# A change to a kernel

A Trainium2 kernel in raw Bass. Each change is traced through the code before it is run; then its result is given, and at the end why.

## The inputs

From the reference program:

~~~python
kernel_name = 'mk_gps_d2_gnn_r32_20c6ea'
~~~

The reference program's inputs, by name, type and shape:

~~~text
x: float32 [3125, 256]
src: int32 [50000]
dst: int32 [50000]
L0_gnn_W1l: float32 [256, 256]
L0_gnn_b1l: float32 [256]
L0_gnn_W1r: float32 [256, 256]
L0_gnn_W2l: float32 [256, 256]
L0_gnn_b2l: float32 [256]
L0_gnn_W2r: float32 [256, 256]
L0_gnn_W3l: float32 [256, 256]
L0_gnn_b3l: float32 [256]
L0_gnn_W3r: float32 [256, 256]
L0_mix_Wqkv: float32 [256, 768]
L0_mix_Wout: float32 [256, 256]
L0_mix_gamma: float32 [256]
L0_ffn_attention_mask: float32 [8, 1, 1, 128]
L0_ffn_wr: float32 [256, 1]
L0_ffn_br: float32 [1]
L0_ffn_w1: float32 [256, 1024]
L0_ffn_b1: float32 [1024]
L0_ffn_w2: float32 [1024, 256]
L0_ffn_b2: float32 [256]
L1_gnn_W: float32 [256, 256]
L1_gnn_att_src: float32 [4, 64]
L1_gnn_att_dst: float32 [4, 64]
L1_gnn_bias: float32 [256]
L1_mix_w_qkv: float32 [256, 768]
L1_mix_b_qkv: float32 [768]
L1_mix_kln_g: float32 [32]
L1_mix_kln_b: float32 [32]
L1_mix_vln_g: float32 [32]
L1_mix_vln_b: float32 [32]
L1_mix_w1: float32 [256, 256]
L1_mix_b1: float32 [256]
L1_mix_w2: float32 [256, 256]
L1_mix_b2: float32 [256]
L1_ffn_sW1: float32 [256, 256]
L1_ffn_sb1: float32 [256]
L1_ffn_sW2: float32 [256, 128]
L1_ffn_sb2: float32 [128]
L1_ffn_sW3: float32 [128, 256]
L1_ffn_sb3: float32 [256]
L1_ffn_eW1: float32 [4, 256, 128]
L1_ffn_eb1: float32 [4, 128]
L1_ffn_eW2: float32 [4, 128, 64]
L1_ffn_eb2: float32 [4, 64]
L1_ffn_eW3: float32 [4, 64, 256]
L1_ffn_eb3: float32 [4, 256]
L1_ffn_gW: float32 [256, 4]
L1_ffn_gb: float32 [4]
~~~

## The kernel

This version passes the check below. Parts that the changes do not touch are left out, as marked.

~~~python
from contextlib import ExitStack
import concourse.bass as bass
from concourse import mybir
F32 = mybir.dt.float32
I32 = mybir.dt.int32
BF16 = mybir.dt.bfloat16
ALU = mybir.AluOpType
ACT = mybir.ActivationFunctionType
AX = mybir.AxisListType
N, D, E = 3125, 256, 50000
P = 125
NB = N // P
# ... lines 13 to 15 left out
U = 4
NG = -(-NT // U)
# ... lines 18 to 24 left out
TB = 4
TOK = TB * P
CHOSEN = max(1, N // 2) - 1
ds = bass.ds
def build(nc, I, out):
    with ExitStack() as ctx:
        def sb(name, shape, dt=F32):
            return ctx.enter_context(nc.sbuf_tensor(name, shape, dt))
        def sem(name):
            return ctx.enter_context(nc.semaphore(name))
        bigk = sb("bigk", [128, NB * D])
        bigv = sb("bigv", [128, NB * D])
# ... lines 37 to 43 left out
        eps = sb("eps", [128, 1])
        ones = sb("ones", [1, P])
# ... lines 46 to 51 left out
        rT = sb("rT", [128, 2, KC * 128])
        st6 = sb("st6", [128, NB, 6])
        mv = sb("mv", [128, NB, 3])
# ... lines 55 to 71 left out
        x1s = sb("x1s", [P, D])
        xls = sb("xls", [P, D])
        lst = sb("lst", [P, 2, 10])
# ... lines 75 to 92 left out
        PS = ctx.enter_context(nc.psum_tensor("PS", [128, 8, 512], F32))
        B = [PS[:, k, :] for k in range(8)]
        psH, psHM, psO = B[1:4]
        psQK, psV = B[4], B[5]
# ... lines 97 to 102 left out
        k_all, v_all, x1_all, q_all = by_block
        xin, h = q_all, x1_all
        xlT = bigk[:, 0:KC * N].rearrange("p (c n) -> p c n", c=KC)
        def blk(t, b):
            return t[:, ds(b, 1), :].rearrange("p a d -> p (a d)")
# ... lines 108 to 110 left out
        junk = bigv[0:P, N:2 * N]
        junk2 = bigv[0:P, 2 * N:2 * N + P]
# ... lines 113 to 127 left out
        Wkv = part(wA, at, KC, 2 * D)
# ... lines 129 to 134 left out
        gbk = bigv[0:P, 0:4 * D].rearrange("p (a d) -> p a d", a=2)
        kvn = bigv[0:P, 1024:1536]
        sq = bigv[0:P, 1536:2048]
        hs = bigv[0:P, 2048:2048 + D + 8]
        gbias = bigv[0:P, 2320:2320 + D]
# ... lines 140 to 146 stand in the diff
        wself = bigv[0:P, 5280:5280 + 4 * NB].rearrange("p (b h) -> p b h", b=NB)
        ss = bigv[0:P, 5380:5412]
        mx4 = bigv[0:P, 5412:5416]
        kx = bigv[0:4, 5416:5417]
        dg4 = bigv[0:4, 5420:5424]
        bmean = bigv[0:1, 5424:5440]
        gbr = bigv[0:1, 5440:5444]
        gl, gx, gr2, ga, gp = [bigv[0:P, 5444 + k * 4 * NB:5444 + (k + 1) * 4 * NB].rearrange("p (b h) -> p b h", b=NB) for k in range(5)]
        g1 = bigv[0:P, 5944:5944 + NB].rearrange("p (b h) -> p b h", b=NB)
# ... lines 156 to 163 left out
        sW1, sW2, sW3 = take(KC, D), take(KC, 128), take(1, D)
        eW1, eW2, eW3 = take(4, KC, 128), take(4, 64), take(4, D)
        gW, sb1, sb2, eb1, eb2 = take(KC, 4), take(KC), take(1), take(4), take(4)
        gT = bigq[:, 0:KC * TOK].rearrange("p (m n) -> p m n", m=KC)
        ffh = [bigq[:, k * TOK:(k + 1) * TOK] for k in range(11)]
# ... lines 169 to 174 left out
        wst = bigv[:, 3200:3200 + 6 * KC * D].rearrange("p (m c d) -> p m c d", m=6, c=KC)
# ... lines 176 to 205 left out
        s_gat = sem("s_gat")
# ... lines 207 to 225 left out
        s_w5 = sem("s_w5")
        s_w6 = sem("s_w6")
        s_a8 = sem("s_a8")
        s_x2 = sem("s_x2")
        s_x2sd = sem("s_x2sd")
        s_x2T = sem("s_x2T")
        s_x2Te = sem("s_x2Te")
        s_hkv = sem("s_hkv")
        s_hs = sem("s_hs")
# ... lines 235 to 240 stand in the diff
        s_pv = sem("s_pv")
        s_kvd = sem("s_kvd")
        s_k4 = sem("s_k4")
        s_k4p = sem("s_k4p")
# ... lines 245 to 255 left out
        s_m = sem("s_m")
        s_msd = sem("s_msd")
        s_mxT = sem("s_mxT")
        s_mxTe = sem("s_mxTe")
        s_mg = sem("s_mg")
        s_mge = sem("s_mge")
        s_gx = sem("s_gx")
        s_gxe = sem("s_gxe")
        s_e1 = sem("s_e1")
# ... lines 265 to 270 stand in the diff
        s_qx = sem("s_qx")
        s_km = sem("s_km")
        s_kmT = sem("s_kmT")
        s_kmB = sem("s_kmB")
# ... lines 275 to 296 left out
        def group_range(eng, b):
            return [eng.value_load(qrun[0:1, k, ds(b, 1)], min_val=k, max_val=NB * NG) for k in range(2)]
        def layer(eng, body):
            body(0, True, False, False)
            body(1, True, True, False)
            with eng.Fori(2, NB) as b:
                body(b, True, True, True)
            body(NB, False, True, True)
# ... lines 305 to 310 stand in the diff
                begin(b)
                with eng.If(q1 > q0):
                    with eng.Fori(q0, q1) as q:
                        step(b, q, b, q + 1)
                step(b, q1, None if last else b + 1, q1)
                end(b)
            with eng.Fori(0, NB - 1) as b:
                body(b, False)
            body(NB - 1, True)
        def ring(q, u):
            return ds(q % RG * U + u, 1)
        @block.sync
        def _(sp):
            sp.wait_ge(s_pad, 2)
            for a, e in enumerate((I["src"], I["dst"])):
# ... lines 326 to 328 left out
            for g in range(5):
                sp.dma_start(xin[0:P, 5 * g:5 * g + 5, :], I["x"].rearrange("(b p) d -> p b d", p=P)[:, 5 * g:5 * g + 5, :]).then_inc(s_x[g], 16)
            for k in range(3):
                sp.dma_start(wst[:, k, :, :], I[f"L0_gnn_W{k+1}l"].rearrange("(c p) d -> p c d", p=128)).then_inc(s_w, 16)
                sp.dma_start(wst[:, 3 + k, :, :], I[f"L0_gnn_W{k+1}r"].rearrange("(c p) d -> p c d", p=128)).then_inc(s_w, 16)
                sp.dma_start(bl[:, k, :], I[f"L0_gnn_b{k+1}l"].rearrange("(a d) -> a d", a=1)).then_inc(s_w, 16)
            sp.dma_start(Wqkv[:, :, :], I["L0_mix_Wqkv"].rearrange("(c p) d -> p c d", p=128)).then_inc(s_mixw, 16)
            sp.dma_start(Wout[:, :, :], I["L0_mix_Wout"].rearrange("(c p) d -> p c d", p=128)).then_inc(s_mixw, 16)
            sp.dma_start(gamma[:, :], I["L0_mix_gamma"].rearrange("(a d) -> a d", a=1).broadcast_to((P, D))).then_inc(s_mixw, 16)
            sp.dma_start(wr[:, :], I["L0_ffn_wr"].rearrange("(c p) o -> p (c o)", p=128), allow_slow_non_contiguous=True).then_inc(s_mixw, 16)
            sp.dma_start(br[:, :], I["L0_ffn_br"].rearrange("(a d) -> a d", a=1).broadcast_to((P, 1))).then_inc(s_mixw, 16)
            sp.dma_start(w1[:, :, :], I["L0_ffn_w1"].rearrange("(c p) d -> p c d", p=128)).then_inc(s_fw, 16)
            sp.dma_start(w2[:, :, :], I["L0_ffn_w2"].rearrange("(c p) d -> p c d", p=128)).then_inc(s_fw, 16)
            sp.dma_start(b1c[:, :], I["L0_ffn_b1"].rearrange("(c p) -> p c", p=128), allow_slow_non_contiguous=True).then_inc(s_fw, 16)
            sp.dma_start(b2r[:, :], I["L0_ffn_b2"].rearrange("(a d) -> a d", a=1)).then_inc(s_fw, 16)
# ... lines 344 to 346 left out
            for L in L4:
# ... lines 348 to 354 left out
                def results(b):
                    if L < 2:
# ... lines 357 to 359 left out
                        sp.sem_inc(s_hfree, 1)
                    else:
                        sp.wait_ge(s_ln, b * 12 + 1)
                        sp.dma_start(xs[:, :], I["x"][ds(b * P, P), :]).then_inc(s_xs, 16)
                own_rows(0)
                with sp.Fori(0, NB - 1) as b:
# ... lines 366 to 368 left out
            row = lambda t: t.rearrange("(a d) -> a d", a=1)
            sp.wait_ge(s_rw, NB)
            sp.wait_ge(s_a8, 1)
            sp.dma_start(Wg[:, :, 0:D], I["L1_gnn_W"].rearrange("(c p) d -> p c d", p=128)).then_inc(s_w4, 16)
            for a, w in enumerate((I["L1_gnn_att_src"], I["L1_gnn_att_dst"])):
# ... lines 374 to 376 left out
            wq = I["L1_mix_w_qkv"].rearrange("(c p) (h t e) -> c t p h e", p=128, t=3, e=32)
            for c in range(KC):
                for t in range(3):
                    to = Wq[:, c, :] if t == 0 else Wkv[:, c, (t - 1) * D:t * D]
                    sp.dma_start(to.rearrange("p (h e) -> p h e", h=8), wq[c, t]).then_inc(s_w4, 16)
            sp.dma_start(m1[:, :, :], I["L1_mix_w1"].rearrange("(c p) d -> p c d", p=128)).then_inc(s_w4, 16)
            sp.dma_start(m2[:, :, :], I["L1_mix_w2"].rearrange("(c p) d -> p c d", p=128)).then_inc(s_w4, 16)
            sp.dma_start(b1m[:, :], I["L1_mix_b1"].rearrange("(c p) -> p c", p=128), allow_slow_non_contiguous=True).then_inc(s_w4, 16)
            sp.wait_ge(s_rank, 4 * NB)
            for a, n in enumerate(("g", "b")):
                for k, t in enumerate(("kln", "vln")):
                    sp.dma_start(gbk[:, a, k * D:(k + 1) * D].rearrange("p (h e) -> p h e", h=8),
                                 I[f"L1_mix_{t}_{n}"].rearrange("(a b e) -> a b e", a=1, b=1).broadcast_to((P, 8, 32))).then_inc(s_w5, 16)
            bs = I["L1_mix_b_qkv"].rearrange("(a h t e) -> t a h e", a=1, t=3, e=32)
            for t in range(3):
                to = bq if t == 0 else bkv[:, (t - 1) * D:t * D]
# ... lines 393 to 400 stand in the diff
            sp.dma_start(sW2, I["L1_ffn_sW2"].rearrange("(c p) d -> p c d", p=128)).then_inc(s_w6, 16)
            sp.dma_start(sW3[:, 0, :], I["L1_ffn_sW3"]).then_inc(s_w6, 16)
            for k in range(4):
                sp.dma_start(eW1[:, k, :, :], I["L1_ffn_eW1"][k].rearrange("(c p) d -> p c d", p=128)).then_inc(s_w6, 16)
            sp.dma_start(eW2, I["L1_ffn_eW2"].rearrange("k p d -> p k d")).then_inc(s_w6, 16)
            sp.dma_start(eW3[0:64, :, :], I["L1_ffn_eW3"].rearrange("k p d -> p k d")).then_inc(s_w6, 16)
            sp.dma_start(gW, I["L1_ffn_gW"].rearrange("(c p) d -> p c d", p=128), allow_slow_non_contiguous=True).then_inc(s_w6, 16)
            sp.dma_start(sb1, I["L1_ffn_sb1"].rearrange("(c p) -> p c", p=128), allow_slow_non_contiguous=True).then_inc(s_w6, 16)
            sp.dma_start(sb2, I["L1_ffn_sb2"].rearrange("(p c) -> p c", c=1), allow_slow_non_contiguous=True).then_inc(s_w6, 16)
            sp.dma_start(eb1, I["L1_ffn_eb1"].rearrange("k p -> p k"), allow_slow_non_contiguous=True).then_inc(s_w6, 16)
            sp.dma_start(eb2[0:64, :], I["L1_ffn_eb2"].rearrange("k p -> p k"), allow_slow_non_contiguous=True).then_inc(s_w6, 16)
            with sp.Fori(0, NB) as b:
                sp.wait_ge(s_hs, b + 1)
                sp.dma_start(gtab[ds(b * P, P), :], hs[:, 0:GW]).then_inc(s_gst, 16)
                sp.wait_ge(s_gst, (b + 1) * 16)
                sp.sem_inc(s_hfree, 1)
            sp.wait_ge(s_gst, NB * 16)
            with sp.Fori(0, NB) as b:
# ... lines 419 to 425 stand in the diff
        def _(pool):
            pool.memset(ident[:, :], 1.0).then_inc(s_id, 1)
            pool.memset(G[:, :, D:GW], 1.0).then_inc(s_id, 1)
            pool.memset(idx[:, :], 0).then_inc(s_id, 1)
            pool.iota(bigv[:, 0:N].bitcast(I32), pattern=[[1, N]], base=0, channel_multiplier=0).then_inc(s_id, 1)
# ... lines 431 to 433 left out
            pool.memset(ones[:, :], 1.0).then_inc(s_id, 1)
            pool.memset(eps[:, :], EPS).then_inc(s_id, 1)
# ... lines 436 to 447 left out
            pool.affine_select(out=triu[:, :], in_=triu[:, :], compare_op=ALU.is_gt, fill=0.0,
                               base=0, pattern=[[1, P]], channel_multiplier=-1).then_inc(s_id, 1)
            pool.wait_ge(s_qe, 2)
            for L in range(4):
# ... lines 452 to 458 stand in the diff
                if L == 0:
                    pool.wait_ge(s_tab0, 5 * 16)
                elif L == 3:
                    pool.wait_ge(s_gst, NB * 16)
                else:
                    pool.wait_ge(s_sto, L * NB * 16)
                groups = pool.value_load(qrun[0:1, 1, NB - 1:NB], min_val=1, max_val=NB * NG)
                def gathers(q, slot):
                    pool.tensor_copy(idxc[:, slot:slot + U], idx[:, ds(q % NG * U, U)]).then_inc(s_ic[L], 1)
                    pool.wait_ge(s_ic[L], q + 1)
                    pool.wait_ge(s_free[L], q + 1)
                    for u in range(U):
                        if not isinstance(q, int):
                            pool.wait_ge(s_gath[L][u], q * 16)
                            pool.sem_inc(s_landed[L], 1)
# ... lines 474 to 476 left out
                with pool.Fori(1, groups, RG) as q:
                    for k in range(RG):
                        gathers(q + k, (k + 1) % RG * U)
                for u in range(LAG):
                    pool.wait_ge(s_gath[L][u], ((groups + (RG - 2)) // RG * RG + 1) * 16)
                    pool.sem_inc(s_landed[L], 1)
                pool.sem_inc(s_gdone, 1)
        @block.vector
        def _(dve):
# ... lines 486 to 488 left out
            dve.tensor_copy(iota[:, :], bigv[:, 0:N].bitcast(I32)).then_inc(s_cnt, 1)
# ... lines 490 to 668 left out
            for i in range(NB):
                dve.tensor_tensor_reduce(junk[:, P * i:P * i + P], wrow[:, P * i:P * i + P], ident[0:P, 0:P], 1.0, 0.0, ALU.mult, ALU.add, wcol[:, i:i + 1]).then_inc(s_wc, 1)
            dve.wait_ge(s_wc, NB + 1)
            for i in range(NB):
                lo, hi = P * i, P * i + P
                if i:
                    dve.wait_ge(s_rank, 4 * i - 1)
                    dve.tensor_scalar(junk[:, 0:lo], wrow[:, 0:lo], wcol[:, i:i + 1], 0.0, ALU.is_ge, ALU.add, accum_out=cnt[:, i, 0:1]).then_inc(s_rank, 1)
                if i < NB - 1:
                    dve.tensor_scalar(junk[:, hi:N], wrow[:, hi:N], wcol[:, i:i + 1], 0.0, ALU.is_gt, ALU.add, accum_out=cnt[:, i, 1:2]).then_inc(s_rank, 1)
                dve.scalar_tensor_tensor(out=junk[:, lo:hi], in0=wrow[:, lo:hi], scalar=wcol[:, i:i + 1], in1=tril[:, :], op0=ALU.is_ge, op1=ALU.mult, accum_out=cnt[:, i, 2:3]).then_inc(s_rank, 1)
                dve.scalar_tensor_tensor(out=junk2, in0=wrow[:, lo:hi], scalar=wcol[:, i:i + 1], in1=triu[:, :], op0=ALU.is_gt, op1=ALU.mult, accum_out=cnt[:, i, 3:4]).then_inc(s_rank, 1)
            nr = 4 * NB - 2
            dve.wait_ge(s_rank, nr)
            dve.tensor_reduce(sel[:, :], cnt[:, :, :], AX.X, ALU.add).then_inc(s_rank, 1)
# ... lines 684 to 686 left out
            for k, (to, bank) in enumerate(((WgT, 0), (WqT, 2))):
                dve.tensor_copy(to, B[bank][:, :].rearrange("p (c o) -> p c o", c=KC)).then_inc(s_pv, 1)
            groups = lambda t, n: t.rearrange("p (g e) -> p g e", g=n)
            dve.wait_ge(s_w5, 12 * 16)
            for k, (t, mean, n) in enumerate(((Wkv.rearrange("p c d -> p (c d)"), cmean, 32), (bkv, bmean, 16))):
                dve.tensor_reduce(mean, groups(t, n), AX.X, ALU.add).then_inc(s_pv, 1)
                dve.wait_ge(s_pv, 3 + 3 * k)
                dve.tensor_scalar(mean, mean, 1.0 / 32, None, ALU.mult).then_inc(s_pv, 1)
                dve.wait_ge(s_pv, 4 + 3 * k)
                dve.tensor_tensor(groups(t, n), groups(t, n), mean.rearrange("p (g e) -> p g e", e=1).broadcast_to((t.shape[0], n, 32)), ALU.subtract).then_inc(s_pv, 1)
            dve.wait_ge(s_pt, 3)
            dve.tensor_copy(Wg[:, :, D:D + 8], B[4][:, 0:16].rearrange("p (c h) -> p c h", c=KC)).then_inc(s_pv, 1)
# ... lines 699 to 706 stand in the diff
                dve.wait_ge(s_x2, n + 2)
                dve.nop(nofuse=True)
                dve.bn_aggr(lst[:, 0, 6:8], lst[:, 0, 0:6]).then_inc(s_x2, 1)
# ... lines 710 to 725 stand in the diff
            dve.tensor_reduce(mx4, asd[:, :, 0:4].rearrange("p b h -> p h b"), AX.X, ALU.max).then_inc(s_k4, 1)
            dve.wait_ge(s_k4p, 1)
            dve.tensor_copy(WqpT, B[0][:, :].rearrange("p (c o) -> p c o", c=KC)).then_inc(s_k4, 1)
            dve.tensor_copy(bqp, B[5][:, 0:KC]).then_inc(s_k4, 1)
            dve.wait_ge(s_k4, 4)
            for c in range(KC):
                dve.tensor_tensor(WqpT[:, c, c * 128:c * 128 + 128], WqpT[:, c, c * 128:c * 128 + 128], ident[:, :], ALU.add).then_inc(s_k4, 1)
            dve.wait_ge(s_k4p, 2)
            dve.tensor_reduce(kx, B[7][0:4, 0:P], AX.X, ALU.max).then_inc(s_k4, 1)
            dve.wait_ge(s_k4, 8)
            dve.tensor_scalar(dg4, ident[0:4, 0:4], kx, None, ALU.mult).then_inc(s_k4, 1)
            dve.wait_ge(s_k4p, 3)
            dve.tensor_copy(Wpp, B[2][:, :].rearrange("p (c o) -> p c o", c=KC)).then_inc(s_k4, 1)
            dve.tensor_tensor(bpp, B[5][:, 4:4 + KC], b1m, ALU.add).then_inc(s_k4, 1)
# ... lines 740 to 743 left out
            dve.tensor_tensor(top, asd[:, :, 4:8], mx4.rearrange("p (b h) -> p b h", b=1).broadcast_to((P, NB, 4)), ALU.add).then_inc(s_k4, 1)
            dve.tensor_copy(tab8[:, :, 0:4], asd[:, :, 4:8]).then_inc(s_k4, 1)
            dve.tensor_tensor(wself, asd[:, :, 0:4], asd[:, :, 4:8], ALU.add).then_inc(s_k4, 1)
            dve.wait_ge(s_k4, 13)
            dve.scalar_tensor_tensor(out=top, in0=top, scalar=0.2, in1=top, op0=ALU.mult, op1=ALU.max).then_inc(s_k4, 1)
            dve.wait_ge(s_k4, 15)
            dve.scalar_tensor_tensor(out=wself, in0=wself, scalar=0.2, in1=wself, op0=ALU.mult, op1=ALU.max).then_inc(s_k4, 1)
            dve.wait_ge(s_k4, 17)
            dve.tensor_tensor(wself, wself, top, ALU.subtract).then_inc(s_k4, 1)
            dve.tensor_copy(identh[:, :], ident[:, :]).then_inc(s_k4, 1)
            for k in range(3):
                dve.tensor_copy(tabh[:, k, :, :], tab8 if k == 0 else tabr).then_inc(s_k4, 1)
                if k < 2:
                    dve.wait_ge(s_k4, 20 + 2 * k)
                    dve.tensor_tensor(tabr, tab8 if k == 0 else tabr, tabh[:, k, :, :], ALU.subtract).then_inc(s_k4, 1)
# ... lines 759 to 776 left out
            def weights(b, q, nb, nq):
# ... lines 778 to 782 left out
                X = PS[:, ds(4 + n % 2, 1), 0:8 * U].rearrange("p a (u h) -> p (a u) h", u=U)
                dve.wait_ge(s_landed[3], q * U + U)
                dve.wait_ge(s_psx, n + 1)
                dve.tensor_tensor(ez[:, :, :], X[:, :, 0:4], G[:, rows4, D:GW], ALU.add).then_inc(s_z, 1)
                dve.wait_ge(s_z, n * 5 + 1)
                dve.scalar_tensor_tensor(out=ez[:, :, :], in0=ez[:, :, :], scalar=0.2, in1=ez[:, :, :], op0=ALU.mult, op1=ALU.max).then_inc(s_z, 1)
                dve.wait_ge(s_z, n * 5 + 2)
                dve.tensor_tensor(ez[:, :, :], ez[:, :, :], X[:, :, 4:8], ALU.subtract).then_inc(s_z, 1)
                dve.wait_ge(s_z, n * 5 + 3)
                dve.tensor_scalar(ez[:, :, :], ez[:, :, :], 0.0, None, ALU.min).then_inc(s_z, 1)
                for u in range(U):
                    dve.wait_ge(s_mm[3], n * U + u + 1)
                    dve.tensor_scalar(oh[:, u, :], iota[:, ds(b * P, P)], dstf[:, ds(q % NG * U + u, 1)], None, ALU.is_equal).then_inc(s_oh[3], 1)
                dve.wait_ge(s_ew, n + 2)
                dve.tensor_tensor(w[:, :, 0:D].rearrange("p u (h f) -> p u h f", h=4), G[:, rows4, 0:D].rearrange("p u (h f) -> p u h f", h=4),
                                  w[:, :, D:GW].rearrange("p u (h f) -> p u h f", f=1).broadcast_to((128, U, 4, 64)), ALU.mult).then_inc(s_z, 1)
            heads4 = lambda t: t.rearrange("p (h f) -> p h f", h=4)
            wide4 = lambda t: t.rearrange("p (h f) -> p h f", f=1).broadcast_to((P, 4, 64))
            def finish(b):
                n = b * 7 + 11
                ws = blk(wself, b)
                S = PS[0:P, ds(b % 2, 1), :].rearrange("p a n -> p (a n)")
                dve.wait_ge(s_hin, (3 * NB + b + 1) * 16)
                dve.tensor_tensor(heads4(ty[:, :]), heads4(st[0:P, 0, :]), wide4(ws), ALU.mult).then_inc(s_gat, 1)
                dve.wait_ge(s_sum, 3 * NB + b + 1)
                dve.tensor_tensor(rs8[:, 0:4], S[:, D:GW], ws, ALU.add).then_inc(s_gat, 1)
                dve.wait_ge(s_gat, n + 2)
                dve.reciprocal(rs8[:, 4:8], rs8[:, 0:4]).then_inc(s_gat, 1)
                dve.tensor_tensor(ty[:, :], ty[:, :], S[:, 0:D], ALU.add).then_inc(s_gat, 1)
                dve.wait_ge(s_gat, n + 4)
                dve.tensor_tensor(heads4(ty[:, :]), heads4(ty[:, :]), wide4(rs8[:, 4:8]), ALU.mult).then_inc(s_gat, 1)
                dve.wait_ge(s_gat, n + 5)
# ... lines 815 to 835 stand in the diff
            dve.wait_ge(s_gxe, 1)
            dve.tensor_reduce(g1, gx, AX.X, ALU.add).then_inc(s_gx, 1)
            dve.wait_ge(s_gx, 3)
            dve.reciprocal(g1, g1).then_inc(s_gx, 1)
            dve.wait_ge(s_gx, 4)
            dve.tensor_tensor(gx, gx, wide(g1), ALU.mult).then_inc(s_gx, 1)
# ... lines 842 to 844 left out
            for i in range(4):
                for j in range(4):
                    if i != j:
# ... lines 848 to 850 left out
                        dve.tensor_tensor(gr2[:, :, i:i + 1], gr2[:, :, i:i + 1], ga[:, :, 0:1], ALU.add).then_inc(s_gx, 1)
                        n += 2
                        dve.wait_ge(s_gx, n)
            dve.tensor_reduce(g1, gx, AX.X, ALU.max).then_inc(s_gx, 1)
            dve.wait_ge(s_gx, n + 1)
            dve.tensor_tensor(gp, gx, wide(g1), ALU.subtract).then_inc(s_gx, 1)
            dve.wait_ge(s_gxe, 2)
            dve.scalar_tensor_tensor(out=gp, in0=gr2, scalar=2.0, in1=gp, op0=ALU.is_lt, op1=ALU.mult).then_inc(s_gx, 1)
            dve.wait_ge(s_gx, n + 3)
            dve.tensor_reduce(g1, gp, AX.X, ALU.add).then_inc(s_gx, 1)
            dve.wait_ge(s_gx, n + 4)
            dve.reciprocal(g1, g1).then_inc(s_gx, 1)
# ... lines 863 to 877 stand in the diff
                act.wait_ge(s_mv, 5 * g + 5)
                act.wait_ge(s_id, 7)
                act.activation(mv[0:P, 5 * g:5 * g + 5, 2], mv[0:P, 5 * g:5 * g + 5, 1], ACT.Sqrt, bias=eps[0:P, :]).then_inc(s_sd, 1)
            for L in L4:
                if L == 0:
                    act.sem_inc(s_hfree, 1)
                    act.sem_inc(s_ho, 1)
                    act.sem_inc(s_kvc, 2)
                if L == 2:
                    act.sem_inc(s_qTe, 1)
                def body(b, sums, rows_, after):
                    if rows_:
                        t = b - 1
                        if L == 2:
                            act.wait_ge(s_qTe, t + 1)
                            act.activation(qsm[:, :], blk(q_all, t), ACT.Copy).then_inc(s_qs, 1)
# ... lines 894 to 897 left out
                        act.activation(rT[:, :, 0:KC * P], psHM[:, :].rearrange("p (a n) -> p a n", a=2)[:, :, 0:KC * P], ACT.Copy).then_inc(s_he, 1)
                        if L == 2:
                            act.wait_ge(s_qT, t + 1)
                            act.activation(qT[:, :], psV[:, 0:KC * P], ACT.Copy).then_inc(s_qTe, 1)
                    if after:
# ... lines 903 to 906 left out
                        if L == 2:
                            for k in range(2):
                                act.wait_ge(s_ln, t * 12 + 3 + 7 * k)
                                act.activation(lst[:, k, 8:9], lst[:, k, 7:8], ACT.Sqrt, bias=eps[0:P, :]).then_inc(s_lna, 1)
                            act.wait_ge(s_xlT, t + 1)
                            act.activation(xlT[:, :, ds(t * P, P)], psA[:, 0:KC * P].rearrange("p (c n) -> p c n", c=KC), ACT.Copy).then_inc(s_xlTe, 1)
                            act.wait_ge(s_rw, t + 1)
                            act.activation(wrow[:, ds(t * P, P)], psC[0:P, 0:P], ACT.Identity, bias=br[:, :]).then_inc(s_wrow, 1)
                    if rows_:
                        t = b - 1
                        if L < 2:
                            act.wait_ge(s_omm, L * NB + t + 1)
                            act.wait_ge(s_hfree, L * NB + t + 1)
                            act.activation(ho[0:P, :], psO[0:P, 0:D], ACT.Relu).then_inc(s_ho, 1)
                        if L == 0:
                            act.wait_ge(s_qkv, t + 1)
                            act.activation(blk(k_all, t), psV[0:P, 0:D], ACT.Copy).then_inc(s_kvc, 1)
                            act.activation(blk(v_all, t), psV[0:P, D:2 * D], ACT.Copy).then_inc(s_kvc, 1)
                layer(act, body)
            act.sem_inc(s_ge, 4)
            act.sem_inc(s_yw, TB)
            act.wait_ge(s_fw, 4 * 16)
            act.wait_ge(s_gdone, 3)
            def ffn(g, blocks):
                for m in range(HC):
                    act.wait_ge(s_st1, g * HC + m + 1)
                    act.activation(hT[:, m, 0:blocks * P], B[m % 4][:, 0:blocks * P], ACT.Gelu_apprx_tanh, bias=b1c[:, m:m + 1]).then_inc(s_ge, 1)
                act.wait_ge(s_wc, NB + 1)
                act.wait_ge(s_st2, g + 1)
                for k in range(blocks):
                    act.activation(blk(yw, g * TB + k), B[4 + k][0:P, 0:D], ACT.Identity, scale=wcol[:, ds(g * TB + k, 1)]).then_inc(s_yw, 1)
            with act.Fori(0, NB // TB) as g:
                ffn(g, TB)
            ffn(NB // TB, NB % TB)
# ... lines 941 to 960 stand in the diff
                for m in range(KC):
                    act.wait_ge(s_p1, g * KC + m + 1)
                    act.activation(gT[:, m, 0:blocks * P], B[m][:, 0:blocks * P], ACT.Gelu, bias=bpp[:, m:m + 1]).then_inc(s_p1e, 1)
            with act.Fori(0, NB // TB) as g:
                mix(g, TB)
            mix(NB // TB, NB % TB)
# ... lines 967 to 969 left out
            def weights(b, q, nb, nq):
                n = q + b
                act.wait_ge(s_z, n * 5 + 4)
                act.activation(wh[:, ds(n % 2 * U, U), D:GW], ez[:, :, :], ACT.Exp).then_inc(s_ew, 1)
                if nb is not None:
                    prepare(nb, nq)
                if nb is b:
                    act.wait_ge(s_z, n * 5 + 5)
                    act.sem_inc(s_free[3], 1)
# ... lines 979 to 989 stand in the diff
                act.activation(blk(gl, b), psO[0:P, 0:4], ACT.Copy).then_inc(s_mge, 1)
# ... lines 991 to 1004 stand in the diff
        @block.tensor
        def _(pe):
            pe.wait_ge(s_id, 14)
            pe.wait_ge(s_row, 1)
# ... lines 1009 to 1028 left out
            for L in L4:
                pe.sem_inc(s_mm[L], U - 1)
                pe.sem_inc(s_free[L], RG)
                if L == 0:
                    pe.sem_inc(s_hT, 1)
                    pe.sem_inc(s_mean, 4)
# ... lines 1035 to 1053 left out
                def add(b, q, first):
# ... lines 1055 to 1134 left out
            def ffn(g, blocks):
                n = blocks * P
                for m in range(HC):
                    pe.wait_ge(s_ge, g * HC + m + 1)
                    for c in range(KC):
                        x = pe.matmul(B[m % 4][:, 0:n], w1[:, c, m * 128:m * 128 + 128], xlT[:, c, ds(g * TOK, n)], start=(c == 0), stop=(c == KC - 1))
                    x.then_inc(s_st1, 1)
                for k in range(blocks):
                    pe.wait_ge(s_yw, g * TB + k + 1)
                    pe.matmul(B[4 + k][0:P, 0:D], ones[:, :], b2r[:, :], start=True, stop=False)
# ... lines 1145 to 1149 left out
            with pe.Fori(0, NB // TB) as g:
                ffn(g, TB)
            ffn(NB // TB, NB % TB)
            pe.wait_ge(s_yw, NB + TB)
            pe.wait_ge(s_w4, 18 * 16)
            for k, (w, bank) in enumerate(((Wg, 0), (Wq, 2))):
                for i in range(KC):
                    for j in range(KC):
                        m = pe.transpose(B[bank][:, j * D + i * 128:j * D + i * 128 + 128], w[:, i, j * 128:j * 128 + 128], ident[:, :])
                m.then_inc(s_pt, 1)
            pe.wait_ge(s_pv, 1)
            pe.wait_ge(s_w5, 12 * 16)
            for i in range(KC):
                for j in range(KC):
                    pe.matmul(B[4][:, i * 8:i * 8 + 8], WgT[:, j, i * 128:i * 128 + 128], A8[:, j, :], start=(j == 0), stop=(j == KC - 1))
            for c in range(KC):
                m = pe.matmul(B[5][:, c:c + 1], bq[:, c * 128:c * 128 + 128], ones[:, 0:1], start=True, stop=True)
            m.then_inc(s_pt, 1)
            pe.wait_ge(s_pv, 10)
# ... lines 1169 to 1191 stand in the diff
                pe.matmul(B[0][:, c * D:c * D + D], bd[:, c, :], WqT[:, c, :], start=True, stop=True)
                m = pe.matmul(B[5][:, c:c + 1], bd[:, c, :], bqc[:, c:c + 1], start=True, stop=True)
            m.then_inc(s_k4p, 1)
            pe.wait_ge(s_k4, 3)
            pe.transpose(B[7][0:4, 0:P], mx4, ident[0:P, 0:P]).then_inc(s_k4p, 1)
# ... lines 1197 to 1206 left out
            pe.sem_inc(s_p1e, 2)
            pe.sem_inc(s_p2x, TB)
            def mix(g, blocks):
                n = blocks * P
                for m in range(KC):
                    pe.wait_ge(s_p1e, g * KC + m + 1)
                    for c in range(KC):
                        x = pe.matmul(B[m][:, 0:n], Wpp[:, c, m * 128:m * 128 + 128], xlT[:, c, ds(g * TOK, n)], start=(c == 0), stop=(c == KC - 1))
                    x.then_inc(s_p1, 1)
                pe.wait_ge(s_p1e, g * KC + 4)
                for k in range(blocks):
                    pe.wait_ge(s_p2x, g * TB + k + 1)
                    pe.matmul(B[4 + k][0:P, 0:D], ones[:, :], b2m, start=True, stop=False)
# ... lines 1220 to 1225 left out
            pe.sem_inc(s_mm[3], U)
            pe.sem_inc(s_free[3], RG)
# ... lines 1228 to 1233 left out
            def spread(b, q):
                n = q + b
                pe.wait_ge(s_ohTe, n + 1)
                for u in range(U):
                    for k in range(3):
                        m = pe.matmul(PS[:, ds(4 + n % 2, 1), 8 * u:8 * u + 8].rearrange("p a h -> p (a h)"),
                                      ohT[:, u * ET:u * ET + ET], tabh[:, k, ds(b, 1), :].rearrange("p a h -> p (a h)"), start=(k == 0), stop=(k == 2))
                m.then_inc(s_psx, 1)
            def edges(b, q, nb, nq):
                n = q + b
                S = PS[0:P, ds(b % 2, 1), 0:GW].rearrange("p a n -> p (a n)")
# ... lines 1245 to 1248 left out
                for u in range(U):
                    pe.matmul(S, oh[:, u, :], wh[:, ds(n % 2 * U + u, 1), :].rearrange("p a d -> p (a d)"), start=False, stop=False, skip_group_check=True).then_inc(s_mm[3], 1)
            def begin(b):
                pe.wait_ge(s_gat, b * 7 + 1)
                pe.matmul(PS[0:P, ds(b % 2, 1), 0:GW].rearrange("p a n -> p (a n)"), zrow[:, 0:P], zrow[:, 0:GW], start=True, stop=False, skip_group_check=True)
            def end(b):
                pe.matmul(PS[0:P, ds(b % 2, 1), 0:GW].rearrange("p a n -> p (a n)"), zrow[:, 0:P], zrow[:, 0:GW], start=False, stop=True, skip_group_check=True).then_inc(s_sum, 1)
            pe.wait_ge(s_k4, 24)
            prepare(0, 0)
# ... lines 1258 to 1279 stand in the diff
                            m = pe.matmul(to[:, 0:n], w, xlT[:, c, ds(g * TOK, n)], start=(c == 0), stop=(c == KC - 1))
                    elif k == 6:
                        for c in range(KC):
                            m = pe.matmul(to[:, 0:n], sW2[:, c, :], ffh[c][:, 0:n], start=(c == 0), stop=(c == KC - 1))
# ... lines 1284 to 1299 stand in the diff
_INS = (["x", "src", "dst"] + [f"L0_gnn_{n}" for k in (1, 2, 3) for n in (f"W{k}l", f"b{k}l", f"W{k}r")]
        + [f"L0_mix_{n}" for n in "Wqkv Wout gamma".split()] + [f"L0_ffn_{n}" for n in "wr br w1 b1 w2 b2".split()]
        + [f"L1_gnn_{n}" for n in "W att_src att_dst bias".split()]
        + [f"L1_mix_{n}" for n in "w_qkv b_qkv kln_g kln_b vln_g vln_b w1 b1 w2 b2".split()]
        + [f"L1_ffn_{n}" for n in "sW1 sb1 sW2 sb2 sW3 sb3 eW1 eb1 eW2 eb2 eW3 eb3 gW gb".split()])
# ... lines 1305 to 1319 left out
~~~

## The check

Each version is built for the chip and then run in the instruction-level simulator with its race detector on. The run must end, and the outputs must be finite and agree with the reference within bounds. A version can fail by a data race, a semaphore race, a deadlock, NaN or inf, wrong values, a read of memory that it has not written, or a refusal by the build. The simulator fills memory that was never written with NaN and refuses most reads of bytes that still belong to an earlier tile. The race detector takes semaphore waits and drains, with what follows from them, as order. Queue order serves between TensorE's matmuls and transposes, except in the row-tile case below; on another engine it does not order a compute instruction's write after an earlier compute instruction's read, whatever the distance. It also counts as data races, when nothing orders them, two engines on one PSUM bank and 32-partition quadrant, reads included; two matmuls from different row tiles of one tiling mode into one bank and quadrant; and two Pool instructions in which different Q7 cores both read or both write the same 16 partitions, the cores being counted from each operand's start partition. A wait on an engine's compute instruction covers its earlier compute instructions. Most reads of SBUF or PSUM bytes last written under another tensor's name are refused, padding included.

## Change 1, to the kernel above

~~~diff
--- before.py
+++ after.py
@@ -140,7 +140,7 @@
         bkv = bigv[0:1, 2576:2576 + 2 * D]
         bq = bigv[0:1, 3088:3088 + D]
         b2m = bigv[0:1, 3344:3344 + D]
-        b3 = bigv[0:1, 3600:3600 + 5 * D]
+        b3 = bigv[0:P, 3600:3600 + 5 * D]
         asd = bigv[0:P, 4880:4880 + 8 * NB].rearrange("p (b h) -> p b h", b=NB)
         tab8 = bigv[0:P, 5080:5080 + 8 * NB].rearrange("p (b h) -> p b h", b=NB)
         tabr = bigv[0:P, 6000:6000 + 8 * NB].rearrange("p (b h) -> p b h", b=NB)
@@ -235,6 +235,7 @@
         s_kvsd = sem("s_kvsd")
         s_hsa = sem("s_hsa")
         s_kvg = sem("s_kvg")
+        s_kvn = sem("s_kvn")
         s_kva = sem("s_kva")
         s_gst = sem("s_gst")
         s_pt = sem("s_pt")
@@ -265,6 +266,7 @@
         s_e2 = sem("s_e2")
         s_tm = sem("s_tm")
         s_acc = sem("s_acc")
+        s_b3 = sem("s_b3")
         s_mix0 = sem("s_mix0")
         s_qkv = sem("s_qkv")
         s_kvc = sem("s_kvc")
@@ -305,6 +307,8 @@
             body(NB + 1, False, False, True)
         def sums_of(L, b):
             return PS[0:P, ds((L * NB + b) % 2, 1), 0:D + 1].rearrange("p a n -> p (a n)")
+        def kv_of(b):
+            return PS[0:P, ds(4 + b % 2, 1), :].rearrange("p a n -> p (a n)")
         def stream(eng, begin, step, end):
             def body(b, last):
                 q0, q1 = [eng.value_load(qrun[0:1, 0, ds(b + k, 1)], min_val=0, max_val=NB * NG) for k in range(2)]
@@ -393,8 +397,8 @@
                 sp.dma_start(to.rearrange("p (h e) -> p h e", h=8), bs[t]).then_inc(s_w5, 16)
             sp.dma_start(gbias, row(I["L1_gnn_bias"]).broadcast_to((P, D))).then_inc(s_w5, 16)
             sp.dma_start(b2m, row(I["L1_mix_b2"])).then_inc(s_w5, 16)
-            sp.dma_start(b3[:, 0:D], row(I["L1_ffn_sb3"])).then_inc(s_w5, 16)
-            sp.dma_start(b3[:, D:5 * D], I["L1_ffn_eb3"].rearrange("(a e) d -> a (e d)", a=1)).then_inc(s_w5, 16)
+            sp.dma_start(b3[:, 0:D], row(I["L1_ffn_sb3"]).broadcast_to((P, D))).then_inc(s_w5, 16)
+            sp.dma_start(b3[:, D:5 * D], I["L1_ffn_eb3"].rearrange("(a e) d -> a (e d)", a=1).broadcast_to((P, 4 * D))).then_inc(s_w5, 16)
             sp.dma_start(gbr, row(I["L1_ffn_gb"])).then_inc(s_w5, 16)
             sp.wait_ge(s_st2, NB // TB + 1)
             sp.dma_start(sW1, I["L1_ffn_sW1"].rearrange("(c p) d -> p c d", p=128)).then_inc(s_w6, 16)
@@ -419,7 +423,7 @@
                 sp.wait_ge(s_gat, b * 7 + 5)
                 sp.dma_start(st[0:P, 0, :], gtab[ds(b * P, P), 0:D]).then_inc(s_hin, 16)
             with sp.Fori(0, NB) as b:
-                sp.wait_ge(s_acc, b * 5 + 6)
+                sp.wait_ge(s_acc, b * 5 + 11)
                 sp.dma_start(out[ds(b * P, P), :], blk(x1_all, b)).then_inc(s_out, 16)
             sp.wait_ge(s_out, NB * 16)
         @block.gpsimd
@@ -452,7 +456,7 @@
                 if L == 3:
                     pool.wait_ge(s_w5, 12 * 16)
                     with pool.Fori(0, NB) as b:
-                        pool.wait_ge(s_x2, b * 9 + 9)
+                        pool.wait_ge(s_kvn, b * 3 + 7)
                         pool.tensor_tensor(kvn, kvn, gbk[:, 0, :], ALU.mult).then_inc(s_kvg, 1)
                         pool.wait_ge(s_kvg, b * 2 + 1)
                         pool.tensor_tensor(kvn, kvn, gbk[:, 1, :], ALU.add).then_inc(s_kvg, 1)
@@ -699,8 +703,8 @@
             dve.tensor_copy(bqc, B[5][:, 0:KC]).then_inc(s_pv, 1)
             dve.wait_ge(s_yw, NB + TB)
             dve.wait_ge(s_rank, 4 * NB)
-            with dve.Fori(0, NB) as b:
-                n = b * 9
+            def rows_in(b):
+                n = b * 6
                 dve.scalar_tensor_tensor(out=x1s[:, :], in0=blk(yw, b), scalar=sel[:, ds(b, 1)], in1=blk(x1_all, b), op0=ALU.mult, op1=ALU.add).then_inc(s_x2, 1)
                 dve.wait_ge(s_x2, n + 1)
                 dve.bn_stats(lst[:, 0, 0:6], x1s[:, :]).then_inc(s_x2, 1)
@@ -710,16 +714,23 @@
                 dve.wait_ge(s_x2sd, b + 1)
                 dve.reciprocal(lst[:, 0, 9:10], lst[:, 0, 8:9]).then_inc(s_x2, 1)
                 dve.wait_ge(s_x2, n + 4)
+                dve.wait_ge(s_x2T, b + 1)
                 dve.tensor_scalar(xls[:, :], x1s[:, :], lst[:, 0, 6:7], lst[:, 0, 9:10], ALU.subtract, ALU.mult).then_inc(s_x2, 1)
                 dve.wait_ge(s_x2, n + 5)
                 dve.tensor_tensor(blk(x1_all, b), x1s[:, :], xls[:, :], ALU.add).then_inc(s_x2, 1)
+            def normed(b):
                 dve.wait_ge(s_kvsd, b * 2 + 1)
-                dve.tensor_reduce(ss[:, 0:16], groups(sq, 16), AX.X, ALU.add).then_inc(s_x2, 1)
+                dve.tensor_reduce(ss[:, 0:16], groups(sq, 16), AX.X, ALU.add).then_inc(s_kvn, 1)
                 dve.wait_ge(s_kvsd, b * 2 + 2)
-                dve.reciprocal(ss[:, 16:32], ss[:, 16:32]).then_inc(s_x2, 1)
-                dve.wait_ge(s_x2, n + 8)
+                dve.reciprocal(ss[:, 16:32], ss[:, 16:32]).then_inc(s_kvn, 1)
+                dve.wait_ge(s_kvn, b * 3 + 6)
                 dve.wait_ge(s_kva, b + 1)
-                dve.tensor_tensor(groups(kvn, 16), groups(psV[0:P, :], 16), ss[:, 16:32].rearrange("p (g e) -> p g e", e=1).broadcast_to((P, 16, 32)), ALU.mult).then_inc(s_x2, 1)
+                dve.tensor_tensor(groups(kvn, 16), groups(kv_of(b), 16), ss[:, 16:32].rearrange("p (g e) -> p g e", e=1).broadcast_to((P, 16, 32)), ALU.mult).then_inc(s_kvn, 1)
+            rows_in(0)
+            with dve.Fori(1, NB) as b:
+                rows_in(b)
+                normed(b - 1)
+            normed(NB - 1)
             dve.wait_ge(s_kvd, 1)
             for c in range(KC):
                 dve.scalar_tensor_tensor(out=bd[:, c, :], in0=psC[:, c * 128:c * 128 + 128], scalar=1.0 / N, in1=bdm[:, :], op0=ALU.mult, op1=ALU.mult).then_inc(s_k4, 1)
@@ -815,21 +826,21 @@
                 dve.tensor_tensor(ty[:, :], ty[:, :], gbias, ALU.add).then_inc(s_gat, 1)
                 dve.wait_ge(s_gat, n + 6)
                 dve.scalar_tensor_tensor(out=blk(x1_all, b), in0=ty[:, :], scalar=0.0, in1=blk(x1_all, b), op0=ALU.max, op1=ALU.add).then_inc(s_gat, 1)
+                dve.wait_ge(s_gat, n + 7)
+                dve.bn_stats(st6[0:P, ds(b, 1), :].rearrange("p a k -> p (a k)"), blk(x1_all, b)).then_inc(s_m, 1)
             prepare(0, 0)
             stream(dve, lambda b: None, weights, finish)
-            dve.wait_ge(s_gat, NB * 7 + 11)
+            dve.wait_ge(s_m, NB)
+            for b in range(NB):
+                dve.bn_aggr(mv[0:P, b, 0:2], st6[0:P, b, :]).then_inc(s_m, 1)
+            dve.wait_ge(s_msd, 1)
+            dve.reciprocal(mv[0:P, :, 2], mv[0:P, :, 2]).then_inc(s_m, 1)
+            dve.wait_ge(s_m, 2 * NB + 1)
             with dve.Fori(0, NB) as b:
-                dve.bn_stats(lst[:, 0, 0:6], blk(x1_all, b)).then_inc(s_m, 1)
-                dve.wait_ge(s_m, b * 4 + 1)
-                dve.nop(nofuse=True)
-                dve.bn_aggr(lst[:, 0, 6:8], lst[:, 0, 0:6]).then_inc(s_m, 1)
-                dve.wait_ge(s_msd, b + 1)
-                dve.reciprocal(lst[:, 0, 9:10], lst[:, 0, 8:9]).then_inc(s_m, 1)
-                dve.wait_ge(s_m, b * 4 + 3)
-                dve.wait_ge(s_mxTe, b * 2 + 1)
-                dve.tensor_scalar(xls[:, :], blk(x1_all, b), lst[:, 0, 6:7], lst[:, 0, 9:10], ALU.subtract, ALU.mult).then_inc(s_m, 1)
+                dve.wait_ge(s_mxT, b + 1)
+                dve.tensor_scalar(xls[:, :], blk(x1_all, b), mv[0:P, ds(b, 1), 0:1].rearrange("p a k -> p (a k)"), mv[0:P, ds(b, 1), 2:3].rearrange("p a k -> p (a k)"), ALU.subtract, ALU.mult).then_inc(s_m, 1)
             wide = lambda t: t.broadcast_to((P, NB, 4))
-            dve.wait_ge(s_mge, NB)
+            dve.wait_ge(s_mge, NB + 1)
             dve.tensor_reduce(g1, gl, AX.X, ALU.max).then_inc(s_gx, 1)
             dve.wait_ge(s_gx, 1)
             dve.tensor_tensor(gx, gl, wide(g1), ALU.subtract).then_inc(s_gx, 1)
@@ -863,15 +874,21 @@
             dve.wait_ge(s_gx, n + 5)
             dve.tensor_tensor(gp, gp, wide(g1), ALU.mult).then_inc(s_gx, 1)
             dve.wait_ge(s_gx, n + 6)
-            def experts(b):
+            with dve.Fori(0, NB) as b:
                 x = blk(x1_all, b)
+                dve.tensor_tensor(x, x, b3[:, 0:D], ALU.add).then_inc(s_b3, 1)
+                for k in range(4):
+                    dve.wait_ge(s_b3, b * 5 + k + 1)
+                    dve.scalar_tensor_tensor(out=x, in0=b3[:, (k + 1) * D:(k + 2) * D], scalar=gp[:, ds(b, 1), k:k + 1].rearrange("p a h -> p (a h)"), in1=x, op0=ALU.mult, op1=ALU.add).then_inc(s_b3, 1)
+            dve.wait_ge(s_b3, 5 * NB)
+            with dve.Fori(0, NB) as b:
+                x = blk(x1_all, b)
+                bank = lambda e: PS[0:P, ds(2 + b % 2 * 3 + e, 1), :].rearrange("p a n -> p (a n)")
                 dve.wait_ge(s_tm, b + 1)
-                dve.tensor_tensor(x, x, B[6][0:P, 0:D], ALU.add).then_inc(s_acc, 1)
+                dve.tensor_tensor(x, x, bank(2)[:, 0:D], ALU.add).then_inc(s_acc, 1)
                 for k in range(4):
-                    dve.wait_ge(s_acc, b * 5 + k + 2)
-                    dve.scalar_tensor_tensor(out=x, in0=B[4 + k // 2][0:P, k % 2 * D:k % 2 * D + D], scalar=gp[:, ds(b, 1), k:k + 1].rearrange("p a h -> p (a h)"), in1=x, op0=ALU.mult, op1=ALU.add).then_inc(s_acc, 1)
-            with dve.Fori(0, NB) as b:
-                experts(b)
+                    dve.wait_ge(s_acc, b * 5 + k + 7)
+                    dve.scalar_tensor_tensor(out=x, in0=bank(k // 2)[:, k % 2 * D:k % 2 * D + D], scalar=gp[:, ds(b, 1), k:k + 1].rearrange("p a h -> p (a h)"), in1=x, op0=ALU.mult, op1=ALU.add).then_inc(s_acc, 1)
         @block.scalar
         def _(act):
             for g in range(5):
@@ -941,20 +958,31 @@
             xT = lambda b: xlT[:, :, ds(b * P, P)]
             two = lambda t: t[:, 0:KC * P].rearrange("p (c n) -> p c n", c=KC)
             act.wait_ge(s_w5, 12 * 16)
-            with act.Fori(0, NB) as b:
-                act.wait_ge(s_x2, b * 9 + 3)
+            def rows_in(b):
+                act.wait_ge(s_x2, b * 6 + 3)
                 act.activation(lst[:, 0, 8:9], lst[:, 0, 7:8], ACT.Sqrt, bias=eps[0:P, :]).then_inc(s_x2sd, 1)
-                act.wait_ge(s_x2T, b + 1)
+                act.wait_ge(s_x2T, b + 2)
                 act.activation(rT[:, 0, 0:KC * P], psH[:, 0:KC * P], ACT.Copy).then_inc(s_x2Te, 1)
                 act.activation(xT(b), two(psH), ACT.Copy).then_inc(s_x2Te, 1)
+            def normed(b):
+                act.wait_ge(s_hkv, b * 2 + 2)
+                act.activation(sq, kv_of(b), ACT.Square).then_inc(s_kvsd, 1)
+                act.wait_ge(s_kvn, b * 3 + 5)
+                act.activation(ss[:, 16:32], ss[:, 0:16], ACT.Sqrt, scale=1.0 / 32, bias=eps[0:P, :]).then_inc(s_kvsd, 1)
+            def table_rows(b):
                 act.wait_ge(s_hkv, b * 2 + 1)
                 act.wait_ge(s_hfree, 2 * NB + b + 1)
                 act.activation(hs, psO[0:P, 0:D + 8], ACT.Copy).then_inc(s_hs, 1)
                 act.activation(blk(asd, b), psO[0:P, D:D + 8], ACT.Copy).then_inc(s_hsa, 1)
-                act.wait_ge(s_hkv, b * 2 + 2)
-                act.activation(sq, psV[0:P, :], ACT.Square).then_inc(s_kvsd, 1)
-                act.wait_ge(s_x2, b * 9 + 7)
-                act.activation(ss[:, 16:32], ss[:, 0:16], ACT.Sqrt, scale=1.0 / 32, bias=eps[0:P, :]).then_inc(s_kvsd, 1)
+            act.activation(ss[:, 0:1], eps[0:P, :], ACT.Sqrt).then_inc(s_x2Te, 1)
+            act.wait_ge(s_x2Te, 1)
+            rows_in(0)
+            table_rows(0)
+            with act.Fori(1, NB) as b:
+                rows_in(b)
+                normed(b - 1)
+                table_rows(b)
+            normed(NB - 1)
             act.wait_ge(s_k4, 18)
             act.activation(wself, wself, ACT.Exp).then_inc(s_k4x, 1)
             def mix(g, blocks):
@@ -979,11 +1007,10 @@
             act.activation(rs8[:, 0:1], eps[0:P, :], ACT.Exp).then_inc(s_ew, 1)
             prepare(0, 0)
             stream(act, lambda b: None, weights, lambda b: None)
-            act.sem_inc(s_mxTe, 1)
+            act.wait_ge(s_m, 2 * NB)
+            act.activation(mv[0:P, :, 2], mv[0:P, :, 1], ACT.Sqrt, bias=eps[0:P, :]).then_inc(s_msd, 1)
             with act.Fori(0, NB) as b:
-                act.wait_ge(s_m, b * 4 + 2)
-                act.activation(lst[:, 0, 8:9], lst[:, 0, 7:8], ACT.Sqrt, bias=eps[0:P, :]).then_inc(s_msd, 1)
-                act.wait_ge(s_mxT, b + 1)
+                act.wait_ge(s_mxT, b + 2)
                 act.activation(rT[:, 0, 0:KC * P], psH[:, 0:KC * P], ACT.Copy).then_inc(s_mxTe, 1)
                 act.activation(xT(b), two(psH), ACT.Copy).then_inc(s_mxTe, 1)
                 act.wait_ge(s_mg, b + 1)
@@ -991,14 +1018,14 @@
             for k, (t, n) in enumerate(((gx, 2), (gp, 32))):
                 act.wait_ge(s_gx, n)
                 act.activation(t, t, ACT.Exp).then_inc(s_gxe, 1)
-            act.sem_inc(s_e2, 4)
+            act.sem_inc(s_e2, 2)
             def experts(g, blocks):
                 n = blocks * P
                 bias = [sb1[:, 0:1], sb1[:, 1:2]] + [eb1[:, k:k + 1] for k in range(4)] + [sb2[:, 0:1]] + [eb2[0:64, k:k + 1] for k in range(4)]
                 for k in range(11):
                     rows_ = 64 if k >= 7 else 128
                     act.wait_ge(s_e1, g * 11 + k + 1)
-                    act.activation(ffh[k][0:rows_, 0:n], B[k % 4][0:rows_, 0:n], ACT.Relu, bias=bias[k]).then_inc(s_e2, 1)
+                    act.activation(ffh[k][0:rows_, 0:n], B[k % 2][0:rows_, 0:n], ACT.Relu, bias=bias[k]).then_inc(s_e2, 1)
             with act.Fori(0, NB // TB) as g:
                 experts(g, TB)
             experts(NB // TB, NB % TB)
@@ -1169,23 +1196,32 @@
             pe.sem_inc(s_hsa, 1)
             pe.sem_inc(s_kva, 1)
             pe.matmul(psC[:, 0:D], zrow[:, 0:128], zrow[:, 0:D], start=True, stop=False, skip_group_check=True)
-            with pe.Fori(0, NB) as b:
-                pe.wait_ge(s_x2, b * 9 + 5)
+            pe.sem_inc(s_x2T, 1)
+            pe.sem_inc(s_kvn, 4)
+            def rows_in(b):
+                pe.wait_ge(s_x2, b * 6 + 5)
                 for c in range(KC):
                     m = pe.transpose(psH[:, c * P:c * P + P], xls[:, c * 128:c * 128 + 128], ident[0:P, 0:P])
                 m.then_inc(s_x2T, 1)
-                pe.wait_ge(s_x2Te, b * 2 + 2)
+                pe.wait_ge(s_x2Te, b * 2 + 3)
                 pe.wait_ge(s_hsa, b + 1)
                 for c in range(KC):
                     m = pe.matmul(psO[0:P, 0:D + 8], rT[:, 0, c * P:c * P + P], Wg[:, c, :], start=(c == 0), stop=(c == KC - 1))
                 m.then_inc(s_hkv, 1)
+                pe.wait_ge(s_kvn, b * 3 + 1)
                 for c in range(KC):
-                    pe.matmul(psV[0:P, :], rT[:, 0, c * P:c * P + P], Wkv[:, c, :], start=(c == 0), stop=False)
-                pe.matmul(psV[0:P, :], ones[:, :], bkv, start=False, stop=True).then_inc(s_hkv, 1)
+                    pe.matmul(kv_of(b), rT[:, 0, c * P:c * P + P], Wkv[:, c, :], start=(c == 0), stop=False)
+                pe.matmul(kv_of(b), ones[:, :], bkv, start=False, stop=True).then_inc(s_hkv, 1)
+            def kv_sum(b):
                 pe.wait_ge(s_kvg, b * 2 + 2)
                 for c in range(KC):
                     m = pe.matmul(psC[:, c * 128:c * 128 + 128], kvn[:, c * 128:c * 128 + 128], kvn[:, D + c * 128:D + c * 128 + 128], start=False, stop=False, skip_group_check=True)
                 m.then_inc(s_kva, 1)
+            rows_in(0)
+            with pe.Fori(1, NB) as b:
+                rows_in(b)
+                kv_sum(b - 1)
+            kv_sum(NB - 1)
             pe.matmul(psC[:, 0:D], zrow[:, 0:128], zrow[:, 0:D], start=False, stop=True, skip_group_check=True).then_inc(s_kvd, 1)
             pe.wait_ge(s_k4, 2)
             for c in range(KC):
@@ -1258,22 +1294,25 @@
             spread(0, 0)
             stream(pe, begin, edges, end)
             pe.wait_ge(s_w6, 14 * 16)
+            pe.sem_inc(s_mxT, 1)
+            pe.sem_inc(s_mge, 1)
             with pe.Fori(0, NB) as b:
-                pe.wait_ge(s_m, b * 4 + 4)
+                pe.wait_ge(s_m, 2 * NB + 2 + b)
                 for c in range(KC):
                     m = pe.transpose(psH[:, c * P:c * P + P], xls[:, c * 128:c * 128 + 128], ident[0:P, 0:P])
                 m.then_inc(s_mxT, 1)
-                pe.wait_ge(s_mxTe, b * 2 + 3)
+                pe.wait_ge(s_mxTe, b * 2 + 2)
+                pe.wait_ge(s_mge, b + 1)
                 for c in range(KC):
                     pe.matmul(psO[0:P, 0:4], rT[:, 0, c * P:c * P + P], gW[:, c, :], start=(c == 0), stop=False)
                 pe.matmul(psO[0:P, 0:4], ones[:, :], gbr, start=False, stop=True).then_inc(s_mg, 1)
-            pe.wait_ge(s_mge, NB)
-            pe.sem_inc(s_acc, 1)
+            pe.wait_ge(s_mge, NB + 1)
+            pe.sem_inc(s_acc, 6)
             def experts(g, blocks):
                 n = blocks * P
                 for k in range(11):
-                    to = B[k % 4]
-                    pe.wait_ge(s_e2, g * 11 + (k + 2 if k < 3 else k + 1))
+                    to = B[k % 2]
+                    pe.wait_ge(s_e2, g * 11 + k + (k > 1) + (k < 2) * (2 - k))
                     if k < 6:
                         for c in range(KC):
                             w = sW1[:, c, k * 128:k * 128 + 128] if k < 2 else eW1[:, k - 2, c, :]
@@ -1284,16 +1323,13 @@
                     else:
                         m = pe.matmul(to[0:64, 0:n], eW2[:, k - 7, :], ffh[k - 5][:, 0:n], start=True, stop=True)
                     m.then_inc(s_e1, 1)
-                pe.wait_ge(s_e2, g * 11 + 15)
+                pe.wait_ge(s_e2, g * 11 + 13)
                 for k in range(blocks):
-                    b = g * TB + k
-                    pe.wait_ge(s_acc, b * 5 + 1)
-                    for e in range(2):
-                        pe.matmul(B[4 + e][0:P, :], ones[:, :], b3[:, (1 + 2 * e) * D:(3 + 2 * e) * D], start=True, stop=False, skip_group_check=True)
-                        for i in range(2):
-                            pe.matmul(B[4 + e][0:P, i * D:i * D + D], ffh[7 + 2 * e + i][0:64, k * P:k * P + P], eW3[0:64, 2 * e + i, :], start=False, stop=(i == 1), skip_group_check=True)
-                    pe.matmul(B[6][0:P, 0:D], ones[:, :], b3[:, 0:D], start=True, stop=False)
-                    pe.matmul(B[6][0:P, 0:D], ffh[6][:, k * P:k * P + P], sW3[:, 0, :], start=False, stop=True).then_inc(s_tm, 1)
+                    pe.wait_ge(s_acc, (g * TB + k) * 5 + 1)
+                    bank = 2 + k % 2 * 3
+                    for e in range(4):
+                        pe.matmul(B[bank + e // 2][0:P, e % 2 * D:e % 2 * D + D], ffh[7 + e][0:64, k * P:k * P + P], eW3[0:64, e, :], start=True, stop=True)
+                    pe.matmul(B[bank + 2][0:P, 0:D], ffh[6][:, k * P:k * P + P], sW3[:, 0, :], start=True, stop=True).then_inc(s_tm, 1)
             with pe.Fori(0, NB // TB) as g:
                 experts(g, TB)
             experts(NB // TB, NB % TB)
~~~

### Trace

1. Hunks in order.
- `b3` grows from 1 to P partitions of `bigv`, columns 3600:4880.
- New semaphores `s_kvn`, `s_b3`.
- `kv_of(b)`: PSUM bank 4 + b % 2.
- SP: the `b3` loads broadcast to P rows; the output store waits `s_acc` ≥ 5b+11.
- Pool: `kvn` scaling waits `s_kvn` ≥ 3b+7.
- DVE: loop split into `rows_in` (6 increments of `s_x2`) and `normed` (3 of `s_kvn`), skewed by one block.
- DVE: `bn_stats` into `st6` inside `finish`, batched `bn_aggr` into `mv`, new waits on `s_m`, `s_mxT`, `s_mge`.
- DVE: bias loop on `s_b3`; expert banks 2-4 or 5-7.
- ACT: `rows_in`, `normed`, `table_rows`, a dummy Sqrt into `ss[:, 0:1]` on `s_x2Te`.
- ACT: one batched Sqrt on `mv`; `s_e2` preset 2; banks `B[k % 2]`.
- PE: presets `s_x2T` 1, `s_kvn` 4, `s_mxT` 1, `s_mge` 1, `s_acc` 6; skewed `kv_sum`; expert matmuls without bias.

2. `b3` region. It ends at 4880, where `asd` starts. Earlier users of partitions 1..124 there include `junk` (3125:6250) and `wst`. The loads follow `sp.wait_ge(s_rank, 4 * NB)`, which is past all `junk` writes, and `wst` was last needed in layer 0. The DMA count on `s_w5` stays 12; a broadcast source is allowed.

3. Counter values. `s_x2` after block b's six instructions: 6b+1..6b+6. `s_kvn`: preset 4, `normed(b)` gives 3b+5 (reduce), 3b+6 (reciprocal), 3b+7 (kvn). `s_x2Te`: dummy 1, then 2b+2, 2b+3. `s_x2T`: preset 1, transpose b gives b+2. `s_hkv`: 2b+1 (psO), 2b+2 (kv). ACT waits 6b+3, b+2, 3b+5; PE waits 6b+5, 2b+3; pool waits 3b+7. All match their producers.

4. Progress. DVE `normed(0)` needs `s_kvsd` 1; ACT `normed(0)` follows ACT `rows_in(1)`, which needs PE transpose 1, which needs `s_x2` ≥ 11 from DVE `rows_in(1)`, issued before `normed(0)`. PE `rows_in(1)` needs `s_hsa` ≥ 2 (`table_rows(0)`, already done) and `s_kvn` ≥ 4 (preset). `rows_in(2)` needs 7, from `normed(0)`. `normed(1)` needs `s_kva` ≥ 2 from `kv_sum(0)`, which follows PE `rows_in(1)` only. At b = 24 the tails `normed(24)`, `kv_sum(24)` meet the same pattern. No cycle forms.

5. `xls`, `psH`, `rT`. DVE write b waits `s_x2T` ≥ b+1, transpose b-1 done. Transpose b follows PE's wait `s_x2Te` ≥ 2b+1 in trip b-1, covering both ACT reads of `psH`. ACT's `rT` write b follows transpose b's increment, which covers the earlier PE reads of `rT`.

6. kv banks. PE writes `kv_of(b)` after `s_kvn` ≥ 3b+1 = 3(b-2)+7, the DVE read of the same bank two blocks back; that read follows `s_kvsd` 2(b-2)+2, so ACT's Square is also done. Within one block ACT reads before DVE. For b = 0, 1, banks 4 and 5 were read by the copies on `s_pv`, covered by `pe.wait_ge(s_pv, 10)`. After the loop `B[5]` is rewritten after `kv_sum(24)`, which follows pool and `s_kvn` 79.

7. Is `x1s` rewritten too early? `rows_in(b)` ends with `dve.tensor_tensor(blk(x1_all, b), x1s, xls, ALU.add)`, increment 6b+6, reading `x1s` and `xls`. `rows_in(b+1)` opens with `scalar_tensor_tensor(out=x1s...)`, with no wait of its own. The old loop had `dve.wait_ge(s_x2, n + 8)` later in each trip, covering that read; it became a wait on `s_kvn`.
- b ≥ 1: `normed(b-1)` lies between, and `dve.wait_ge(s_kvn, b * 3 + 6)` waits on a DVE reciprocal issued after the add, so it covers the add.
- b = 0: the order is `rows_in(0)`, then directly `rows_in(1)` in `Fori(1, NB)`. The last wait is `s_x2` ≥ 5, which covers the `tensor_scalar`, not the add (6). The next DVE instruction writes all of `x1s`. No wait, no drain is printed between them, and no wait on another engine sits there either. The first covering wait, `s_x2` ≥ 7, comes after the write.
By the check, queue order on DVE does not order a write after an earlier read. The read of `x1s` at increment 6 and the write at increment 7 are unordered on every schedule.

8. Dummy Sqrt. It writes `ss[:, 0:1]` (column 5380, inside `junk`) after `act.wait_ge(s_w5, 192)`, whose DMAs followed `s_rank` ≥ 100, so `junk` is finished. DVE's reduce into `ss[:, 0:16]` follows `s_kvsd` 1, a later ACT instruction. `act.wait_ge(s_x2Te, 1)` orders the increment before later ones.

9. `sq`, `ss`, `kvn`. Square b follows ACT's wait `s_kvn` ≥ 3(b-1)+5, the last reduce of `sq`. Reduce b follows Square b, later than Sqrt b-1. Sqrt b writes `ss[:, 16:32]` after 3b+5, a DVE instruction later than the kvn multiply b-1. `kvn` write b waits `s_kva` ≥ b+1, `kv_sum(b-1)`.

10. Presets. PE increments `s_x2T` and `s_kvn` while DVE may already wait for `s_x2T` ≥ 1; the transpose increment depends on that same DVE write, so only the preset meets it. The first `s_kvn` increments follow `s_hkv`, after the preset.

11. Final norm. `s_m`: 25 stats, 25 aggregates (50), reciprocal 51, `xls` b gives 52+b; PE waits 2·25+2+b. ACT Sqrt waits 50. `xls` write b waits `s_mxT` ≥ b+1. `s_mxTe` without preset gives 2b+2, matching PE. `psO` write waits `s_mge` ≥ b+1. The first ACT write into `xT(0)` follows transpose 0, later on PE than the mix matmuls that read `xlT`.

12. Experts. `s_e2` preset 2; activation j = 11g+k gives j+3. Waits: k=0 11g+2 and k=1 11g+2 (activation 11g-1, previous k=10, bank 0, covering k=9); k ≥ 2 11g+k+1, activation k-2 on the same bank. k=6 waits activation 4, past inputs 0, 1; k=7 waits activation 5, past input 2; k=10 needs 5, has 8. 11g+13 is activation 10. `s_acc` preset 6: block b ends at 5b+11, SP matches; PE's 5b+1 is block b-2's end. TB is 4, so k % 2 equals b % 2. Two `start=True` matmuls in one bank accumulate nothing, and the Trainium skill, PSUM — Partial Sum Buffer, says `first_mm` clears bits and leaves data. Whether bank 2 is `psHM` in use here: no late use is printed.

13. Weighing. Steps 2-6 and 8-12 close. Step 7 leaves a write of `x1s` in `rows_in(1)` unordered after its read at the end of `rows_in(0)`, certain on every schedule and met on the first skewed trip, before any later section. The forecast is a data race on `x1s`.

Verdict before the run: it fails with a data race (chance of passing: 8 in 100).

### Result

The version failed with a data race.

~~~text
RaceCondition: Single-core race (core 0)
WRITE(x1s) without proper synchronization with prior op READ(x1s) which is DVE instruction #2467, but this WRITE is only synchronized with DVE instructions through #2466.
Prior Instruction I-2977 : DVE TensorTensor wait:S[s_x2]>=5 out=[dt.float32@bigx_set:[[6400, 125], [1, 256]]] in=[dt.float32@x1s_set:[[256, 125], [1, 256]], dt.float32@xls_set:[[256, 125], [1, 256]]] op=AluOpType.add  update:S[s_x2]++1
Current Instruction I-2983 : DVE TensorScalarPtr out=[dt.float32@x1s_set:[[256, 125], [1, 256]]] in=[dt.float32@bigq_set:R[DVE_tmp_2988][[6400, 125], [1, 256]], dt.float32@sel_set:R[DVE_tmp_2992][[25, 125], [1, 1]], dt.float32@bigx_set:R[DVE_tmp_2994][[6400, 125], [1, 256]]] op0=AluOpType.mult reverse0=False op1=AluOpType.add reverse1=False apply_transpose=False is_tensor_scalar_addr=False is_scalar_tensor_tensor=True is_tensor_tensor_scan=False negate_second_output=False  update:S[s_x2]++1
~~~

## Trying a fix

Step 7 found this fault. The message's prior read, waiting on `s_x2` >= 5, is the add that ends `rows_in(0)`; the write of `x1s` opens `rows_in(1)`. A DVE wait for `s_x2` >= 6 between the two calls supplies the missing order, and only this first trip lacks it.

~~~diff
--- before.py
+++ after.py
@@ -728,4 +728,5 @@
                 dve.tensor_tensor(groups(kvn, 16), groups(kv_of(b), 16), ss[:, 16:32].rearrange("p (g e) -> p g e", e=1).broadcast_to((P, 16, 32)), ALU.mult).then_inc(s_kvn, 1)
             rows_in(0)
+            dve.wait_ge(s_x2, 6)
             with dve.Fori(1, NB) as b:
                 rows_in(b)
~~~

The six increments of `rows_in(0)` bring `s_x2` to exactly 6, all from DVE, so the wait must be met and covers the add. Later trips keep the wait on `s_kvn` in `normed(b - 1)`. No count changes and no cycle forms. The remaining risk is a hidden second fault: `b3` on more partitions, the new PSUM banks or the expert counts, where some neighbouring lines are left out. Chance of passing: 80 in 100.

The patched version passed the check.

The run confirms that one wait between `rows_in(0)` and the loop orders the write of `x1s` after its read. The patched version was not run on a chip. The patch cures the fault and keeps the whole change.

## Why change 1 failed

The deciding rule is the check's: on an engine other than TensorE, queue order does not order a compute instruction's write after an earlier compute instruction's read. In the passing kernel both instructions stood in one loop, and `dve.wait_ge(s_x2, n + 8)` came between the add and the next trip's write. The skew left no such wait at the boundary between the peeled block and the loop.

Harm on a chip is not settled here: the Trainium skill, "VectorE: DVE Perf Modes", measures stale data for a same-engine read after write, which is a different hazard.

The trace in hindsight. Step 7 decided it. Its claim that `normed` covers the trips with b ≥ 1 is borne out in the simulator, since the patched version has no other wait there.

Step 4's "follows PE `rows_in(1)` only" is true of PE's order alone. `kv_sum(0)` also waits for `s_kvg` ≥ 2 from Pool, which waits for `s_kvn` ≥ 7 from `normed(0)`. That comes before `normed(1)`, so no cycle forms.

Step 2 ("`wst` was last needed in layer 0"), step 6 (the readers of banks 4 and 5 before `s_pv` 10) and step 12 (bank 2) rested partly on left-out lines. The patched version differs from the failing one by one wait, so its pass closes those doubts for the simulator.

To carry over. When a loop is split and skewed with a peeled first trip, list which waits in the moved tail used to cover the last reads of a scratch buffer on the same engine, and check the boundary between the peeled trip and the first loop trip, where that tail does not run.
